# A change to a kernel

A Trainium2 kernel in Tile for eight cores. Each change is traced through the code before it is run; then its result is given, and at the end why.

## The inputs

From the reference program:

~~~python
kernel_name = 'mk_prb_d1_jaxref_r8_00089e'
~~~

The reference program's inputs, by name, type and shape, before any split over the cores:

~~~text
L0_attn_hidden_states: bfloat16 [4, 1024, 256]
L0_attn_W_in: bfloat16 [256, 4640]
L0_attn_b_in: bfloat16 [4640]
L0_attn_conv_w: bfloat16 [2560, 4]
L0_attn_conv_b: bfloat16 [2560]
L0_attn_A_log: bfloat16 [32]
L0_attn_D_param: bfloat16 [32]
L0_attn_dt_bias: bfloat16 [32]
L0_attn_norm_w: bfloat16 [2048]
L0_attn_W_out: bfloat16 [2048, 256]
L0_attn_b_out: bfloat16 [256]
L0_attn_mup_vector: bfloat16 [4640]
L0_ffn_W_router: bfloat16 [8, 256]
L0_ffn_W_sgate: bfloat16 [1, 256]
L0_ffn_Ws_gate_up: bfloat16 [256, 1408]
L0_ffn_Ws_down: bfloat16 [704, 256]
L0_ffn_We_gate_up: bfloat16 [8, 256, 352]
L0_ffn_We_down: bfloat16 [8, 176, 256]
~~~

## The kernel

This version passes the check below.

~~~python
import ml_dtypes
import numpy as np
from concourse import bass, mybir
from concourse.libnrt import (
    PhysicalAddress,
    get_dma_mask_from_physical,
    logical_to_physical_core_id,
)
ACT = mybir.ActivationFunctionType
OP = mybir.AluOpType
BF = mybir.dt.bfloat16
F32 = mybir.dt.float32
AX = mybir.AxisListType
NT = 4
T = 512
NJ = 20
NH = 32
NF = 17
BIG = 30000.0
LN88 = 4.4773368
K_SEG = 123
def input_shard_spec():
    return {"L0_attn_hidden_states": (("core_a", "core_b"), "hbm", None)}
def _consts():
    p = np.arange(128)
    ident = np.eye(128, dtype=np.float32)
    same = (p[:, None] // 64) == (p[None, :] // 64)
    upto = (same & (p[:, None] <= p[None, :])).astype(np.float32)
    after = (same & (p[:, None] > p[None, :])).astype(np.float32)
    ind = [np.repeat((p // 64 == c).astype(np.float32)[:, None], 128, 1) for c in (0, 1)]
    mean = np.zeros((128, 2, 32), np.float32)
    rows = np.zeros((128, 8, 128), np.float32)
    for u in range(2):
        mean[:, u, u] = 1.0 / 256
    for gi in range(8):
        rows[32 * (gi // 2) + gi % 2, gi, :] = 1.0
    mean, rows = mean.reshape(128, 64), rows.reshape(128, 1024)
    ones = np.ones((128, 128), np.float32)
    eye64 = (p[:, None] % 64 == np.arange(64)[None, :]).astype(np.float32)
    vc = np.zeros((128, 2, 128), np.float32)
    for j in range(1, 64):
        vc[:, :, 47 + j] = ((p % 64) == j)[:, None]
    for odd in range(2):
        for sp in range(3):
            for c in range(2):
                vc[:, odd, 111 + 6 * odd + sp * 2 + c] = (p // 64) == c
    vc = vc.reshape(128, 256)
    small = np.concatenate([ident, -upto, -after, -ind[0], -ind[1], ones, eye64, vc, mean, rows], 1)
    r = np.zeros((128, 1024), np.float32)
    col = np.arange(1024)
    for sp in range(3):
        for h in range(16):
            r[sp * 16 + h] = (col // 64) == h
    for j in range(1, 64):
        r[47 + j] = np.where(col % 64 < j, -BIG, 0.0)
    return small.astype(ml_dtypes.bfloat16), r.astype(ml_dtypes.bfloat16)
def _peer(arm, rank):
    base = arm.logical - arm.logical % 8
    pa = PhysicalAddress.from_phys(
        logical_to_physical_core_id(base + rank, arm.node_id_4), node_id=arm.node_id_4
    )
    return pa, get_dma_mask_from_physical(arm.pa.phys, pa.phys)
def kernel(tc, ins, outs):
    nc = tc.nc
    ins = {k: t[tuple(slice(None) for _ in t.shape)] for k, t in ins.items()}
    out = outs[0][:, :, :]
    x_in = ins["L0_attn_hidden_states"]
    w_in = ins["L0_attn_W_in"]
    small_np, r_np = _consts()
    small_dram = nc.inline_tensor(small_np, "cst_small")
    r_dram = nc.inline_tensor(r_np, "cst_r")
    pools = []
    def open_pool(**kw):
        cm = kw.pop("kind")(**kw)
        pool = cm.__enter__()
        pools.append(cm)
        return pool
    sb = open_pool(kind=tc.sbuf_pool, name="sb", bufs=1)
    wk = open_pool(kind=tc.sbuf_pool, name="wk", bufs=2)
    cbp_pool = open_pool(kind=tc.sbuf_pool, name="cbpool", bufs=3)
    dr = open_pool(kind=tc.tile_pool, name="dr", bufs=1, space=bass.MemoryType.DRAM)
    psum = [
        open_pool(kind=tc.psum_pool, name="half", bufs=1),
        open_pool(kind=tc.psum_pool, name="mmp", bufs=6),
    ]
    def S(shape, dt, name, tag=None):
        return sb.tile(shape, dt, name=name, tag=tag or name)
    def PB(name, dt=F32, shape=(128, 512)):
        return psum[1].tile(list(shape), dt, name=name, tag="mm")
    def PAIR(name):
        return psum[0].tile([128, 2, 512], F32, name=name, tag="pair")
    v, a, g, pe = nc.vector, nc.scalar, nc.gpsimd, nc.tensor
    zero = S([128, 256], BF, "zero")
    g.memset(zero[:], 0.0)
    eps = S([128, 1], F32, "eps")
    g.memset(eps[:], 1e-5)
    tiny = S([128, 1], F32, "tiny")
    g.memset(tiny[:], 1e-37)
    dummy = S([128, 1], F32, "dummy")
    x_sb = S([128, NT, 256], BF, "x_sb")
    nc.sync.dma_start(out=x_sb[:], in_=x_in[0].rearrange("(i p) d -> p i d", p=128))
    cst = S([128, small_np.shape[1]], BF, "cst")
    nc.sync.dma_start(out=cst[:, 0:832], in_=small_dram[:, 0:832])
    ident = cst[:, 0:128]
    upto = cst[:, 128:256]
    after = cst[:, 256:384]
    ind = [cst[:, 384:512], cst[:, 512:640]]
    ones = cst[:, 640:768]
    eye64 = cst[:, 768:832]
    vconst = cst[:, 832:1088].rearrange("p (o c) -> p o c", o=2)
    mean = cst[:, 1088:1152].rearrange("p (a b) -> p a b", a=2)
    rows = cst[:, 1152:2176].rearrange("p (a b) -> p a b", a=8)
    winx = S([128, 2, 2592], BF, "winx", "D")
    winz = S([128, 2, 2048], BF, "winz", "Z")
    wv = w_in.rearrange("(k p) c -> p k c", p=128)
    vr = S([88, 128], BF, "vr")
    nc.scalar.dma_start(out=vr[0:36, :], in_=ins["L0_attn_b_in"][0:4608].rearrange("(j p) -> j p", p=128))
    nc.scalar.dma_start(out=vr[36:72, :], in_=ins["L0_attn_mup_vector"][0:4608].rearrange("(j p) -> j p", p=128))
    nc.sync.dma_start(out=winx[:, :, 2048:2592], in_=wv[:, :, 4096:4640])
    a.activation(dummy[:], eps[:], ACT.Sqrt)
    cw = S([NJ, 512], BF, "cw")
    nc.sync.dma_start(out=cw[:], in_=ins["L0_attn_conv_w"].rearrange("(j p) k -> j (p k)", p=128))
    nc.sync.dma_start(out=vr[72:88, :], in_=ins["L0_attn_norm_w"].rearrange("(j p) -> j p", p=128))
    wr = S([9, 256], BF, "wr")
    nc.sync.dma_start(out=wr[0:8, :], in_=ins["L0_ffn_W_router"][:, :])
    nc.sync.dma_start(out=wr[8:9, :], in_=ins["L0_ffn_W_sgate"][:, :])
    hv = S([128, 5, 32], BF, "hv")
    hsrc = (
        ins["L0_attn_b_in"][4608:4640],
        ins["L0_attn_mup_vector"][4608:4640],
        ins["L0_attn_dt_bias"],
        ins["L0_attn_A_log"],
        ins["L0_attn_D_param"],
    )
    for n in range(4):
        nc.sync.dma_start(out=hv[:, n, :], in_=hsrc[n].partition_broadcast(128))
    for q in range(4):
        nc.sync.dma_start(
            out=winx[:, :, q * 512 : q * 512 + 512], in_=wv[:, :, 2048 + q * 512 : 2560 + q * 512]
        )
    cb = S([128, NJ, 64], BF, "cb")
    cbv = ins["L0_attn_conv_b"].rearrange("(j r q) -> r j q", r=2, q=64)
    for r in range(2):
        nc.sync.dma_start(out=cb[64 * r : 64 * r + 1, :, :], in_=cbv[r : r + 1, :, :])
    nc.sync.dma_start(out=cst[:, 832:2176], in_=small_dram[:, 832:2176])
    nc.sync.dma_start(out=hv[:, 4, :], in_=hsrc[4].partition_broadcast(128))
    bo = S([128, 256], BF, "bo")
    nc.sync.dma_start(out=bo[:], in_=ins["L0_attn_b_out"].partition_broadcast(128))
    wgu = S([128, 2, 2, 2112], BF, "wgu", "B")
    wg, wu = wgu[:, 0], wgu[:, 1]
    we = ins["L0_ffn_We_gate_up"]
    wsv = ins["L0_ffn_Ws_gate_up"]
    for k in range(2):
        ks = slice(k * 128, (k + 1) * 128)
        for dst, c0, s0 in ((wg, 0, 0), (wu, 176, 704)):
            nc.sync.dma_start(
                out=dst[:, k, 0:1408].rearrange("p (e c) -> p e c", e=8),
                in_=we[:, ks, c0 : c0 + 176].rearrange("e p c -> p e c"),
            )
            nc.sync.dma_start(out=dst[:, k, 1408:2112], in_=wsv[ks, s0 : s0 + 704])
    rrs = [S([128, 2, 1024], BF, "rr%d" % n) for n in range(2)]
    for n in range(2):
        for hf in range(2):
            nc.sync.dma_start(out=rrs[n][:, hf, :], in_=r_dram[:, :])
    for q in range(2):
        nc.sync.dma_start(out=winz[:, :, q * 1024 : (q + 1) * 1024], in_=wv[:, :, q * 1024 : (q + 1) * 1024])
    wd = S([128, NF, 256], BF, "wd")
    wo = S([128, 16, 256], BF, "wo")
    mv = S([128, NT, 2], F32, "mv")
    gat = dr.tile([8, NT, 128, 256], BF, name="gat")
    rstd = S([128, NT], F32, "rstd")
    xn_b = wk.tile([128, 2, NT, 256], BF, name="xn_b", tag="gt")
    xn_hi, xn_lo = xn_b[:, 0], xn_b[:, 1]
    xnT = S([128, 2, T], BF, "xnT")
    xnTl = wk.tile([128, 2, T], BF, name="xnTl", tag="rb")
    xnTh = S([128, 2, 4], BF, "xnTh")
    g.memset(xnTh[:], 0.0)
    par = S([128, 1], F32, "par")
    for i in range(NT):
        st = wk.tile([128, 6], F32, name="bst", tag="bst")
        v.bn_stats(st[:], x_sb[:, i, :])
        v.bn_aggr(mv[:, i, :], st[:])
    a.activation(rstd[:], mv[:, :, 1], ACT.Sqrt, bias=eps[:, 0:1])
    v.reciprocal(rstd[:], rstd[:])
    for i in range(NT):
        v.tensor_scalar(xn_hi[:, i, :], x_sb[:, i, :], mv[:, i, 0:1], rstd[:, i : i + 1], OP.subtract, OP.mult)
    order_eng = {mybir.EngineType.SP, mybir.EngineType.PE, mybir.EngineType.Activation, mybir.EngineType.Pool}
    man = tc.manual_schedule(engines=order_eng)
    man.__enter__()
    xf = wk.tile([128, NT, 256], F32, name="xf", tag="sq")
    for i in range(NT):
        g.tensor_scalar(xf[:, i, :], x_sb[:, i, :], mv[:, i, 0:1], rstd[:, i : i + 1], OP.subtract, OP.mult)
    g.tensor_tensor(xn_lo, xf[:], xn_hi, OP.subtract)
    warm = PB("warm")
    for _ in range(22):
        pe.matmul(warm[:, 0:256], zero[:, 0:128], zero[:], start=True, stop=True)
    def conv_taps(eng, c0, c1):
        eng.tensor_tensor(
            diag[:, c0:c1, :],
            eye64.unsqueeze(1).broadcast_to([128, c1 - c0, 64]),
            wcf[:, c0:c1].unsqueeze(2).broadcast_to([128, c1 - c0, 64]),
            OP.mult,
        )
    tp = PB("tp_hi", BF, (128, 2, T))
    for i in range(NT):
        for k in range(2):
            pe.transpose(tp[:, k, i * 128 : (i + 1) * 128], xn_hi[:, i, k * 128 : (k + 1) * 128], ident)
    v.tensor_copy(xnT[:, 0, :], tp[:, 0, :])
    a.copy(xnT[:, 1, :], tp[:, 1, :])
    vecs = S([128, 88], F32, "vecs")
    tv = PB("tv", BF, (128, 88))
    pe.transpose(tv[:], vr[:], ident[0:88, 0:88])
    v.tensor_copy(vecs[:], tv[:])
    mup = vecs[:, 36:72]
    bx = vecs[:, 16:36]
    tw = PB("tw", BF, (128, 4, NJ))
    cwk = cw[:].rearrange("j (p k) -> j k p", k=4)
    for k in range(4):
        pe.transpose(tw[:, k, :], cwk[:, k, :], ident[0:NJ, 0:NJ])
    wconv = S([128, NJ, 4], F32, "wconv")
    v.tensor_tensor(
        wconv[:].rearrange("p j k -> p k j"), tw[:], mup[:, 16:36].unsqueeze(1).broadcast_to([128, 4, NJ]), OP.mult
    )
    diag = S([128, NJ * 4, 64], BF, "diag", "C")
    wcf = wconv[:].rearrange("p j k -> p (j k)")
    xnl = S([128, 2, 4], BF, "xnl")
    v.tensor_copy(xnl[:], xnT[:, :, T - 4 : T])
    groups = [list(range(8))]
    with tc.collective(replica_groups=groups, shared_outs=[xnTh[:]], sems=1, stream="halo") as cc:
        for arm in tc.SwitchCoreId([mybir.EngineType.Pool], n=128):
            rank = arm.logical % 8
            pa, mask = _peer(arm, rank ^ 1)
            g.memset(par[:], float(rank % 2))
            if rank % 2 == 0:
                cc.remote_dma(
                    xnTh[:],
                    xnl[:],
                    remote_sem=cc.sems[0],
                    pid=pa.pnc,
                    routing_id=pa.rid,
                    dma_engine_mask=mask,
                )
            else:
                cc.wait_entry_barrier(synchronizes=[xnTh[:]])
                cc.wait_inc(cc.sems[0], bin(mask).count("1"), acquire=[xnTh[:]])
    conv_taps(v, 64, 80)
    conv_taps(g, 0, 32)
    conv_taps(g, 32, 64)
    twr = PB("twr", BF, (128, 2, 10))
    for k in range(2):
        pe.transpose(twr[:, k, 0:9], wr[:, k * 128 : (k + 1) * 128], ident[0:9, 0:9])
    wrT = S([128, 2, 10], BF, "wrT")
    v.tensor_copy(wrT[:, :, 0:9], twr[:, :, 0:9])
    bz = S([128, 16], F32, "bz")
    v.tensor_mul(bz[:], vecs[:, 0:16], mup[:, 0:16])
    xp = S([128, NJ, 516], BF, "xp", "A")
    x_tok = S([128, NT, NJ, 128], BF, "x_tok")
    def in_proj(j, on_act):
        ps = PB("inx")
        for k in range(2):
            pe.matmul(ps[:], winx[:, k, j * 128 : (j + 1) * 128], xnT[:, k, :], start=(k == 0), stop=(k == 1))
        if on_act:
            a.activation(xp[:, j, 4:516], ps[:], ACT.Identity, bias=bx[:, j : j + 1])
        else:
            v.tensor_scalar(xp[:, j, 4:516], ps[:], bx[:, j : j + 1], None, OP.add)
    for j in (16, 17, 18, 19):
        in_proj(j, j % 2)
    dps = PB("dps", F32, (128, NT, 32))
    for i in range(NT):
        for k in range(2):
            pe.matmul(
                dps[:, i, :],
                xnT[:, k, i * 128 : (i + 1) * 128],
                winx[:, k, 2560:2592],
                start=(k == 0),
                stop=(k == 1),
            )
    hb = S([128, 32], F32, "hb")
    v.tensor_tensor(hb[:], hv[:, 0, :], hv[:, 1, :], OP.mult)
    v.tensor_tensor(hb[:], hb[:], hv[:, 2, :], OP.add)
    dt = S([128, NT, 32], F32, "dt")
    bch = lambda ap: ap.unsqueeze(1).broadcast_to([128, NT, 32])
    v.tensor_tensor(dt[:], dps[:], bch(hv[:, 1, :]), OP.mult)
    v.tensor_tensor(dt[:], dt[:], bch(hb[:]), OP.add)
    a.activation(dt[:], dt[:], ACT.Softplus)
    lnd = S([128, NT, 32], F32, "lnd")
    a.activation(lnd[:], dt[:], ACT.Ln, bias=tiny[:, 0:1])
    la = S([128, NT, 32], F32, "la")
    v.tensor_tensor(la[:], lnd[:], bch(hv[:, 3, :]), OP.add)
    v.tensor_scalar(la[:], la[:], LN88, None, OP.min)
    in_proj(0, 0)
    in_proj(1, 1)
    a.activation(la[:], la[:], ACT.Exp)
    def split3(src, dsts, nm, shape):
        rem = src
        for n, d in enumerate(dsts):
            v.tensor_copy(d, rem)
            if n < 2:
                nr = wk.tile([128, 128], F32, name="rem" + nm, tag="rem")
                nrv = nr[:].rearrange("p (i h) -> p i h", i=shape)
                v.tensor_sub(nrv, rem, d)
                rem = nrv
    las = S([128, 3, NT, 32], BF, "las")
    split3(la[:], [las[:, n] for n in range(3)], "a", NT)
    for j in (2, 3):
        in_proj(j, j % 2)
    tpl = PB("tp_lo", BF, (128, 2, T))
    for k in range(2):
        for i in range(NT):
            pe.transpose(tpl[:, k, i * 128 : (i + 1) * 128], xn_lo[:, i, k * 128 : (k + 1) * 128], ident)
    v.tensor_copy(xnTl[:], tpl[:])
    for j in (4, 5, 6):
        in_proj(j, j % 2)
    rps = PB("rps", F32, (128, NT, 9))
    for i in range(NT):
        n = 0
        for src in (xnT, xnTl):
            for k in range(2):
                pe.matmul(
                    rps[:, i, :],
                    src[:, k, i * 128 : (i + 1) * 128],
                    wrT[:, k, 0:9],
                    start=(n == 0),
                    stop=(n == 3),
                )
                n += 1
    lg = S([128, NT, 9], F32, "lg")
    v.tensor_copy(lg[:], rps[:])
    mx = S([128, NT, 8], F32, "mx")
    for i in range(NT):
        v.max(mx[:, i, :], lg[:, i, 0:8])
    ex = S([128, NT, 9], F32, "ex")
    v.tensor_tensor(ex[:, :, 0:8], lg[:, :, 0:8], mx[:, :, 0:1].broadcast_to([128, NT, 8]), OP.subtract)
    v.tensor_scalar(ex[:, :, 8:9], lg[:, :, 8:9], -1.0, 80.0, OP.mult, OP.min)
    a.activation(ex[:], ex[:], ACT.Exp)
    for j in range(7, 12):
        in_proj(j, j % 2)
    sums = PB("sums", F32, (128, 4, 128))
    for m, mat in enumerate((upto, after, ind[0], ind[1])):
        for n in range(3):
            pe.matmul(
                sums[:, m, :],
                mat,
                las[:, n].rearrange("p i h -> p (i h)"),
                start=(n == 0),
                stop=(n == 2),
            )
    esum = S([128, 4, NT, 32], F32, "esum")
    a.activation(esum[:].rearrange("p m i h -> p m (i h)"), sums[:], ACT.Exp)
    sm = S([128, NT, 2], F32, "sm")
    v.tensor_reduce(sm[:, :, 0:1], ex[:, :, 0:8], AX.X, OP.add)
    v.tensor_scalar(sm[:, :, 1:2], ex[:, :, 8:9], 1.0, None, OP.add)
    v.reciprocal(sm[:], sm[:])
    cwt = S([128, NT, 10], BF, "cwt")
    msk = S([128, NT, 8], F32, "msk")
    v.tensor_tensor(msk[:], lg[:, :, 0:8], mx[:, :, 1:2].broadcast_to([128, NT, 8]), OP.is_ge)
    v.tensor_mul(msk[:], msk[:], ex[:, :, 0:8])
    v.tensor_tensor(cwt[:, :, 0:8], msk[:], sm[:, :, 0:1].broadcast_to([128, NT, 8]), OP.mult)
    v.tensor_copy(cwt[:, :, 8:9], sm[:, :, 1:2])
    for j in range(12, 16):
        in_proj(j, j % 2)
    wdec = S([128, NT, 32], BF, "wdec")
    v.tensor_tensor(wdec[:], esum[:, 1], dt[:], OP.mult)
    halo = PB("halo", F32, (128, NJ, 4))
    for j in range(NJ):
        for k in range(2):
            pe.matmul(
                halo[:, j, 0:3],
                winx[:, k, j * 128 : (j + 1) * 128],
                xnTh[:, k, 1:4],
                start=(k == 0),
                stop=(k == 1),
            )
    hal = S([128, NJ, 3], F32, "hal")
    v.tensor_tensor(hal[:], halo[:, :, 0:3], bx.unsqueeze(2).broadcast_to([128, NJ, 3]), OP.add)
    v.tensor_scalar(xp[:, :, 1:4], hal[:], par[:, 0:1], None, OP.mult)
    dec = S([128, 8, 8], F32, "dec")
    for r in range(4):
        v.tensor_copy(
            dec[32 * r : 32 * r + 32].rearrange("p (i c) g -> p c i g", c=2),
            esum[32 * r : 32 * r + 32, 2:4].rearrange("p c i (g r) -> p c i g r", r=4)[:, :, :, :, r],
        )
    dcum = S([128, 8, 8], F32, "dcum")
    g.tensor_copy(dcum[:, 1, :], dec[:, 0, :])
    for n in range(2, 8):
        g.tensor_tensor(dcum[:, n, :], dcum[:, n - 1, :], dec[:, n - 1, :], OP.mult)
    def conv_group(i, js):
        cv = PAIR("cv")
        w = len(js) * 64
        for r in range(2):
            pe.matmul(
                cv[:, r, 0:w],
                ones[64 * r : 64 * r + 1, :],
                cb[64 * r : 64 * r + 1, js[0] : js[0] + len(js), :],
                start=True,
                stop=False,
                skip_group_check=True,
            )
        for n, j in enumerate(js):
            for k in range(4):
                for r in range(2):
                    rs = slice(64 * r, 64 * r + 64)
                    pe.matmul(
                        cv[:, r, n * 64 : n * 64 + 64],
                        xp[rs, j, 1 + k + i * 128 : 129 + k + i * 128],
                        diag[rs, j * 4 + k, :],
                        start=False,
                        stop=(k == 3),
                        skip_group_check=True,
                    )
        a.activation(
            x_tok[:, i, js[0] : js[0] + len(js), :].rearrange("p j (r q) -> p j r q", r=2),
            cv[:, :, 0:w].rearrange("p r (j q) -> p j r q", q=64),
            ACT.Silu,
        )
    BC = [16, 17, 18, 19]
    conv_group(0, BC)
    cwp = PB("cwp", BF, (9, NT, 128))
    for i in range(NT):
        pe.transpose(cwp[:, i, :], cwt[:, i, 0:9], ident)
    cwT = S([9, NT, 128], BF, "cwT")
    v.tensor_copy(cwT[:], cwp[:])
    scr2 = dr.tile([9, T], BF, name="scr2")
    nc.sync.dma_start(out=scr2[:], in_=cwT[:].rearrange("e i t -> e (i t)"))
    def gate_rows(j):
        t = cbp_pool.tile([128, T], BF, name="cbc", tag="cbc")
        q = j * 128
        end = min(q + 128, 2112)
        while q < end:
            e = min(q // 176, 8)
            nxt = end if e == 8 else min(end, (e + 1) * 176)
            nc.sync.dma_start(
                out=t[q - j * 128 : nxt - j * 128, :], in_=scr2[e, :].partition_broadcast(nxt - q)
            )
            q = nxt
        return t
    hid = S([128, NF, T], BF, "hid")
    gate = {j: gate_rows(j) for j in range(3)}
    def ffn_up(j):
        m = min(128, 2112 - j * 128)
        ga = PB("ga")
        ua = PB("ua")
        for dst, w in ((ga, wg), (ua, wu)):
            for k in range(2):
                pe.matmul(dst[0:m, :], w[:, k, j * 128 : j * 128 + m], xnT[:, k, :], start=(k == 0), stop=(k == 1))
        if j not in gate:
            gate[j] = gate_rows(j) if j <= 11 else gate[11]
        cbc = gate[j]
        sg = wk.tile([128, 512], BF, name="sg", tag="sg")
        a.activation(sg[0:m, :], ga[0:m, :], ACT.Silu)
        eng = g if j % 3 == 1 and j < 12 else v
        eng.tensor_tensor(sg[0:m, :], sg[0:m, :], cbc[0:m, :], OP.mult)
        v.tensor_mul(hid[0:m, j, :], ua[0:m, :], sg[0:m, :])
    wov = ins["L0_attn_W_out"].rearrange("(j p) d -> p j d", p=128)
    wev = ins["L0_ffn_We_down"].flatten_outer_dims().rearrange("(j p) d -> p j d", p=128)
    wsd = ins["L0_ffn_Ws_down"]
    def late_load(n):
        if n < 4:
            nc.sync.dma_start(out=wo[:, 4 * n : 4 * n + 4, :], in_=wov[:, 4 * n : 4 * n + 4, :])
        elif n < 7:
            j0, j1 = 4 * (n - 4), min(4 * (n - 3), 11)
            nc.sync.dma_start(out=wd[:, j0:j1, :], in_=wev[:, j0:j1, :])
        elif n == 7:
            nc.sync.dma_start(out=wd[:, 11:16, :], in_=wsd[0:640, :].rearrange("(j p) d -> p j d", p=128))
            nc.sync.dma_start(out=wd[0:64, 16, :], in_=wsd[640:704, :])
    conv_group(1, BC)
    ffn_up(0)
    conv_group(2, BC)
    ffn_up(1)
    conv_group(3, BC)
    cum = S([128, NT, 32], F32, "cum")
    v.tensor_copy(cum[:].rearrange("p i h -> p (i h)"), sums[:, 0, :])
    vt = S([128, NT, 32], F32, "vt")
    v.tensor_sub(vt[:], lnd[:], cum[:])
    vpad = wk.tile([128, NT, 2, 128], BF, name="vpad", tag="rb")
    for i in range(NT):
        v.tensor_copy(vpad[:, i], vconst[:, i % 2].unsqueeze(1).broadcast_to([128, 2, 128]))
    vpv = vpad[:].rearrange("p i f c -> p (i f) c")
    split3(
        vt[:].rearrange("p i (f h) -> p (i f) h", f=2), [vpv[:, :, n * 16 : (n + 1) * 16] for n in range(3)], "v", 8
    )
    cs = S([128, NT, 3, 32], BF, "cs")
    split3(cum[:], [cs[:, :, n, :] for n in range(3)], "c", NT)
    lps = PB("lps", BF, (128, 8, 128))
    for u in range(8):
        pe.transpose(lps[:, u, :], vpv[:, u, :], ident)
    lt = S([128, 8, 128], BF, "lt")
    v.tensor_copy(lt[:], lps[:])
    cps = PB("cps", BF, (96, NT, 128))
    for i in range(NT):
        pe.transpose(cps[:, i, :], cs[:, i].rearrange("p n h -> p (n h)"), ident)
    cumT = S([96, NT, 128], BF, "cumT")
    v.tensor_copy(cumT[:], cps[:])
    scr = dr.tile([3, 32, NT, 2, 64], BF, name="scr")
    nc.sync.dma_start(out=scr[:].rearrange("n h i c t -> (n h) i (c t)"), in_=cumT[:])
    for i in range(NT):
        for n in range(3):
            row = 111 + 6 * (i % 2) + 2 * n
            nc.sync.dma_start(
                out=rrs[i // 2][row : row + 2].rearrange("c f (h t) -> c (f h) t", t=64),
                in_=scr[n, :, i].rearrange("h c t -> c h t"),
            )
    bc_ch = wk.tile([128, 4, T], BF, name="bc_ch", tag="gt")
    ce = S([128, NT, 8, 128], BF, "ce", "D")
    st = S([128, 9, 512], BF, "st")
    def blocks(t):
        return t.rearrange("p (b q) -> p b q", q=64)
    def per_block(t):
        return t.unsqueeze(2).broadcast_to([128, 8, 64])
    def weighted(i):
        bw = wk.tile([128, 8, 4, 32], BF, name="bw", tag="bw")
        v.tensor_tensor(
            bw[:],
            x_tok[:, i, 16:18, :].rearrange("p j (g s) -> p (j g) s", g=4).unsqueeze(2).broadcast_to([128, 8, 4, 32]),
            wdec[:, i].rearrange("p (g r) -> p g r", r=4).unsqueeze(3).broadcast_to([128, 8, 4, 32]),
            OP.mult,
        )
        return bw
    def chunk_states(i, bw):
        sp = [PB("sp0"), PB("sp1")]
        for gi in range(8):
            for r in range(4):
                h = gi * 4 + r
                for c in range(2):
                    pe.matmul(
                        sp[c][32 * r : 32 * r + 32, gi * 64 : gi * 64 + 64],
                        bw[64 * c : 64 * c + 64, gi, r, :],
                        x_tok[64 * c : 64 * c + 64, i, h // 2, (h % 2) * 64 : (h % 2) * 64 + 64],
                        start=True,
                        stop=True,
                    )
        for c in range(2):
            n = 2 * i + c
            if n == 0:
                v.tensor_copy(st[:, 1, :], sp[0][:])
            else:
                tmp = wk.tile([128, 512], F32, name="rtmp", tag="rtmp")
                g.tensor_tensor(blocks(tmp[:]), blocks(st[:, n, :]), per_block(dec[:, n, :]), OP.mult)
                v.tensor_tensor(st[:, n + 1, :], sp[c][:], tmp[:], OP.add)
    def c_rows(i):
        bp = PB("bp", BF, (128, 4, 128))
        for n in range(4):
            pe.transpose(bp[:, n, :], x_tok[:, i, 16 + n, :], ident)
        v.tensor_copy(bc_ch[:, :, i * 128 : (i + 1) * 128], bp[:])
        ct = wk.tile([128, 8, 4, 32], BF, name="ct", tag="rb")
        g.tensor_tensor(
            ct[:],
            x_tok[:, i, 18:20, :].rearrange("p j (g s) -> p (j g) s", g=4).unsqueeze(2).broadcast_to([128, 8, 4, 32]),
            esum[:, 0, i].rearrange("p (g r) -> p g r", r=4).unsqueeze(3).broadcast_to([128, 8, 4, 32]),
            OP.mult,
        )
        return ct
    def c_scaled(i, ct):
        cp = PB("cp", BF, (128, 8, 128))
        for gi in range(8):
            pe.transpose(cp[:, gi, :], ct[:, gi].rearrange("p r s -> p (r s)"), ident)
        v.tensor_copy(ce[:, i], cp[:])
    acc = S([128, NT, 256], F32, "acc")
    g.tensor_tensor(acc[:], x_sb[:], bo[:].unsqueeze(1).broadcast_to([128, NT, 256]), OP.add)
    g.memset(st[:, 0, :], 0.0)
    def fold(n):
        for j in range(2 * n, 2 * n + 2) if n >= 0 else ():
            a.activation(wo[:, j, :], wo[:, j, :], ACT.Copy, scale=vecs[:, 72 + j : 73 + j])
    cts, xws = {}, {}
    for i in range(NT):
        conv_group(i, list(range(0, 8)))
        ffn_up(3 * i + 2)
        fold(2 * i - 4)
        cts[i] = c_rows(i)
        conv_group(i, list(range(8, 16)))
        late_load(2 * i)
        ffn_up(3 * i + 3)
        fold(2 * i - 3)
        if i:
            c_scaled(i - 1, cts[i - 1])
        xws[i] = weighted(i)
        if i:
            chunk_states(i - 1, xws[i - 1])
        late_load(2 * i + 1)
        ffn_up(3 * i + 4)
    chunk_states(3, xws[3])
    sz = S([128, 16, T], BF, "sz", "A")
    def gate_z(j):
        zp = PB("zp")
        for k in range(2):
            pe.matmul(zp[:], winz[:, k, j * 128 : (j + 1) * 128], xnT[:, k, :], start=(k == 0), stop=(k == 1))
        a.activation(sz[:, j, :], zp[:], ACT.Silu, bias=bz[:, j : j + 1], scale=mup[:, j : j + 1])
    gate_z(0)
    cbh = PAIR("cbh")
    cbp = [cbh[:, 0], cbh[:, 1], PB("cbp")[:], PB("cbp")[:]]
    for i in range(NT):
        for c in range(2):
            t0 = i * 128 + c * 64
            for gh in range(2):
                for r in range(4):
                    rs = slice(32 * r, 32 * r + 32)
                    col = (i * 2 + gh) * 64
                    pe.matmul(
                        cbp[r][64 * c : 64 * c + 64, col : col + 64],
                        bc_ch[rs, gh, t0 : t0 + 64],
                        bc_ch[rs, 2 + gh, t0 : t0 + 64],
                        start=True,
                        stop=True,
                    )
    cbm = S([128, NT, 2, 4, 64], BF, "cbm")
    for r in range(4):
        v.tensor_copy(
            cbm[:, :, :, r, :],
            cbp[r].rearrange("p (i f t) -> p i f t", i=NT, f=2),
        )
    dskip = S([128, NH, 64], BF, "dskip", "C")
    v.tensor_tensor(
        dskip[:],
        eye64.unsqueeze(1).broadcast_to([128, NH, 64]),
        hv[:, 4, :].unsqueeze(2).broadcast_to([128, NH, 64]),
        OP.mult,
    )
    ffn_up(14)
    gate_z(2)
    gate_z(4)
    c_scaled(3, cts[3])
    with tc.collective(replica_groups=groups, shared_outs=[st[:]], sems=1) as cc:
        for arm in tc.SwitchCoreId([mybir.EngineType.Pool], n=128):
            rank = arm.logical % 8
            pa, mask = _peer(arm, rank ^ 1)
            if rank % 2 == 0:
                cc.remote_dma(
                    st[:, 0, :],
                    st[:, 8, :],
                    remote_sem=cc.sems[0],
                    pid=pa.pnc,
                    routing_id=pa.rid,
                    dma_engine_mask=mask,
                )
            else:
                cc.wait_entry_barrier(synchronizes=[st[:, 0, :]])
                cc.wait_inc(cc.sems[0], bin(mask).count("1"), acquire=[st[:, 0, :]])
    for n in range(1, 8):
        tmp = wk.tile([128, 512], F32, name="rtmp", tag="rtmp")
        g.tensor_tensor(blocks(tmp[:]), blocks(st[:, 0, :]), per_block(dcum[:, n, :]), OP.mult)
        g.tensor_tensor(st[:, n, :], st[:, n, :], tmp[:], OP.add)
    ffn_up(15)
    gate_z(6)
    gate_z(8)
    ffn_up(16)
    for j in (10, 12, 14):
        gate_z(j)
    for _ in range(2):
        pools.pop().__exit__(None, None, None)
    psum[:] = [
        open_pool(kind=tc.psum_pool, name="half2", bufs=2, reuse_waits="tile"),
        open_pool(kind=tc.psum_pool, name="mmp2", bufs=4, reuse_waits="tile"),
    ]
    nc.sync.dma_start(
        out=gat[:].rearrange("r i p d -> p (r i) d"), in_=zero[:].unsqueeze(1).broadcast_to([128, 32, 256])
    )
    mall = S([128, NT, NH, 64], BF, "mall", "B")
    mts = [mall[:, i] for i in range(NT)]
    def within(i, filler=()):
        filler = iter(filler)
        for qd in range(4):
            sgp = PB("sgp")
            pe.matmul(
                sgp[:],
                lt[0:K_SEG, i * 2 + qd // 2, :],
                rrs[i // 2][0:K_SEG, qd // 2, (qd % 2) * 512 : (qd % 2) * 512 + 512],
                start=True,
                stop=True,
            )
            for f in (next(filler, None),):
                if f:
                    f()
            ee = wk.tile([128, 512], BF, name="ee", tag="sg")
            a.activation(ee[:], sgp[:], ACT.Exp)
            v.tensor_tensor(
                mts[i][:, qd * 8 : qd * 8 + 8, :].rearrange("p (g r) t -> p g r t", r=4),
                ee[:].rearrange("p (g r t) -> p g r t", g=2, r=4),
                cbm[:, i, qd // 2, (qd % 2) * 2 : (qd % 2) * 2 + 2, :].unsqueeze(2).broadcast_to([128, 2, 4, 64]),
                OP.mult,
            )
    def skip(i, f, eng):
        half = lambda t: t.rearrange("p (g f h) t -> p f g h t", f=2, h=2)[:, f]
        for_m = half(mts[i])
        eng.tensor_tensor(for_m, for_m, half(dskip[:]), OP.add)
    def ffn_down(i, parts):
        fp = []
        def part(lo, hi):
            if not fp:
                fp.append(PB("fp", F32, (128, 256)))
            for j in range(lo, hi):
                m = min(128, 2112 - j * 128)
                pe.matmul(
                    fp[0][:], hid[0:m, j, i * 128 : (i + 1) * 128], wd[0:m, j, :], start=(j == 0), stop=(j == NF - 1)
                )
            if hi == NF:
                v.tensor_tensor(acc[:, i, :], fp[0][:], acc[:, i, :], OP.add)
        cuts = [NF * n // parts for n in range(parts + 1)]
        return [lambda lo=lo, hi=hi: part(lo, hi) for lo, hi in zip(cuts, cuts[1:])]
    osb = S([128, NT, 256], BF, "osb")
    def scan_half(i, f, gt, sq):
        mt = mts[i]
        yp = PAIR("yp")
        for gi in range(8):
            for hh in range(2):
                h = gi * 4 + 2 * f + hh
                for c in range(2):
                    cs_ = slice(64 * c, 64 * c + 64)
                    pe.matmul(
                        yp[64 * hh : 64 * hh + 64, c, gi * 64 : gi * 64 + 64],
                        x_tok[cs_, i, h // 2, hh * 64 : hh * 64 + 64],
                        mt[cs_, h, :],
                        start=(gi == 0),
                        stop=False,
                        skip_group_check=True,
                    )
        for c in range(2):
            for gi in range(8):
                for hh in range(2):
                    r = 2 * f + hh
                    rs = slice(32 * r, 32 * r + 32)
                    pe.matmul(
                        yp[64 * hh : 64 * hh + 64, c, gi * 64 : gi * 64 + 64],
                        st[rs, 2 * i + c, gi * 64 : gi * 64 + 64],
                        ce[rs, i, gi, c * 64 : c * 64 + 64],
                        start=False,
                        stop=True,
                        skip_group_check=True,
                    )
        gv = gt[:].rearrange("p (g f) (c t) -> p f c g t", f=2, c=2)[:, f]
        zv = sz[:, :, i * 128 : (i + 1) * 128].rearrange("p (g f) (c t) -> p f c g t", f=2, c=2)[:, f]
        v.tensor_tensor(gv, yp[:].rearrange("p c (g t) -> p c g t", t=64), zv, OP.mult)
    def square(i, f, gt, sq, eng):
        fv = lambda t: t[:].rearrange("p (g f) t -> p f g t", f=2)[:, f]
        if eng is v:
            v.tensor_mul(fv(sq), fv(gt), fv(gt))
        else:
            a.activation(fv(sq), fv(gt), ACT.Square)
    def scan_tiles(i):
        shape = [128, 16, 128]
        gt = S(shape, BF, "gt%d" % i, "rr%d" % (i - 2)) if i > 1 else wk.tile(shape, BF, name="gt", tag="gt")
        sq = wk.tile(shape, BF, name="sq", tag="sq")
        return gt, sq
    def scan_out(i):
        y = scan_tiles(i)
        return y
    def variance(i, gt, sq):
        vp = PB("vp", F32, (128, 128))
        for n in range(4):
            for q in range(4):
                pe.matmul(
                    vp[32 * q : 32 * q + 32, :], mean[:, n // 2, :], sq[:, 4 * q + n, :], start=(n == 0), stop=(n == 3)
                )
        s8 = wk.tile([128, 128], F32, name="s8", tag="s8")
        a.activation(s8[:], vp[:], ACT.Sqrt, bias=eps[:, 0:1])
        rs8 = wk.tile([128, 128], BF, name="rs8", tag="rs8")
        with nc.allow_low_precision("the factor multiplies bf16 operands"):
            v.reciprocal(rs8[:], s8[:])
        return gt, rs8
    def normalize(i, gt, rs8):
        rb = wk.tile([128, 8, 128], BF, name="rb", tag="rb")
        for q in range(2):
            rbp = PB("rbp", F32, (128, 4, 128))
            for n in range(4):
                pe.matmul(rbp[:, n, :], rows[:, 4 * q + n, :], rs8[:], start=True, stop=True)
            qs = slice(4 * q, 4 * q + 4)
            a.copy(rb[:, qs, :], rbp[:])
            gq = gt[:].rearrange("p (g f) t -> p g f t", f=2)[:, qs]
            v.tensor_tensor(gq, gq, rb[:, qs].unsqueeze(2).broadcast_to([128, 4, 2, 128]), OP.mult)
        return gt
    ov = out.rearrange("b s d -> (b s) d").rearrange("(r i p) d -> i p r d", r=8, p=128)
    def project(cc, i, yn):
        op = PB("op", F32, (128, 256))
        for j in range(16):
            pe.matmul(op[:], yn[:, j, :], wo[:, j, :], start=(j == 0), stop=(j == 15))
        v.tensor_tensor(osb[:, i, :], op[:], acc[:, i, :], OP.add)
        nc.sync.dma_start(out=ov[i][:, 0, :], in_=osb[:, i, :])
        for arm in tc.SwitchCoreId([mybir.EngineType.Pool], n=128):
            rank = arm.logical % 8
            if rank != 0:
                pa, mask = _peer(arm, 0)
                cc.remote_dma(
                    gat[rank, i],
                    osb[:, i, :],
                    remote_sem=cc.sems[i],
                    pid=pa.pnc,
                    routing_id=pa.rid,
                    dma_engine_mask=mask,
                )
            else:
                total = 0
                for src in range(1, 8):
                    base = arm.logical - rank
                    spa = logical_to_physical_core_id(base + src, arm.node_id_4)
                    total += bin(get_dma_mask_from_physical(spa, arm.pa.phys)).count("1")
                if i == 0:
                    cc.wait_entry_barrier(synchronizes=[gat[:]])
                cc.wait_inc(cc.sems[i], total, acquire=[gat[:, i]])
        nc.sync.dma_start(out=ov[i][:, 1:8, :], in_=gat[1:8, i].rearrange("r p d -> p r d"))
    with tc.collective(replica_groups=groups, shared_outs=[gat[:]], sems=NT, stream="gather") as cc:
        down = [ffn_down(i, 8 if i < 2 else 2) for i in range(NT)]
        for i in range(NT):
            within(i, down[i // 2][4 * (i % 2) : 4 * (i % 2) + 4])
            if i in (0, 2):
                skip(i // 2, 0, v)
        g.tensor_tensor(
            wo[:, 8:16, :], wo[:, 8:16, :], vecs[:, 80:88].unsqueeze(2).broadcast_to([128, 8, 256]), OP.mult
        )
        ys = [scan_tiles(i) for i in range(2)]
        for n in range(8):
            gate_z(2 * n + 1)
            if n % 2:
                if n > 3:
                    ys.append(scan_tiles(n // 2))
                scan_half(n // 2, 0, *ys[n // 2])
                skip(n // 2, 1, v)
                if n < 5:
                    skip(n // 2 + 2, 0, v)
        a.activation(dummy[:], eps[:], ACT.Sqrt)
        square(0, 0, *ys[0], a)
        scan_half(0, 1, *ys[0])
        square(0, 1, *ys[0], v)
        scan_half(1, 1, *ys[1])
        square(1, 0, *ys[1], a)
        down[2][0]()
        down[2][1]()
        square(1, 1, *ys[1], a)
        n0 = variance(0, *ys[0])
        scan_half(2, 1, *ys[2])
        n1 = variance(1, *ys[1])
        square(2, 0, *ys[2], a)
        yn0 = normalize(0, *n0)
        square(2, 1, *ys[2], a)
        scan_half(3, 1, *ys[3])
        square(3, 0, *ys[3], a)
        yn1 = normalize(1, *n1)
        square(3, 1, *ys[3], v)
        n2 = variance(2, *ys[2])
        project(cc, 0, yn0)
        yn2 = normalize(2, *n2)
        n3 = variance(3, *ys[3])
        project(cc, 1, yn1)
        down[3][0]()
        yn3 = normalize(3, *n3)
        down[3][1]()
        project(cc, 2, yn2)
        project(cc, 3, yn3)
    man.__exit__(None, None, None)
    for cm in reversed(pools):
        cm.__exit__(None, None, None)
~~~

## The check

Each version is built for the chip and then run in the instruction-level simulator with its race detector on. The run must end, and the outputs must be finite and agree with the reference within bounds. A version can fail by a data race, a semaphore race, a deadlock, NaN or inf, wrong values, a read of memory that it has not written, or a refusal by the build. The simulator fills memory that was never written with NaN and refuses most reads of bytes that still belong to an earlier tile. Tile gives a tile its slot at its first write; tiles of one tag take their slots in the order in which the code first writes them, while other ready work may be reordered; a deadlock over slots is found when the kernel is built.

## Change 1, to the kernel above

~~~diff
--- before.py
+++ after.py
@@ -113,7 +113,7 @@
     winx = S([128, 2, 2592], BF, "winx", "D")
     winz = S([128, 2, 2048], BF, "winz", "Z")
     wv = w_in.rearrange("(k p) c -> p k c", p=128)
-    vr = S([88, 128], BF, "vr")
+    vr = S([92, 128], BF, "vr")
     nc.scalar.dma_start(out=vr[0:36, :], in_=ins["L0_attn_b_in"][0:4608].rearrange("(j p) -> j p", p=128))
     nc.scalar.dma_start(out=vr[36:72, :], in_=ins["L0_attn_mup_vector"][0:4608].rearrange("(j p) -> j p", p=128))
     nc.sync.dma_start(out=winx[:, :, 2048:2592], in_=wv[:, :, 4096:4640])
@@ -121,6 +121,7 @@
     cw = S([NJ, 512], BF, "cw")
     nc.sync.dma_start(out=cw[:], in_=ins["L0_attn_conv_w"].rearrange("(j p) k -> j (p k)", p=128))
     nc.sync.dma_start(out=vr[72:88, :], in_=ins["L0_attn_norm_w"].rearrange("(j p) -> j p", p=128))
+    nc.sync.dma_start(out=vr[88:92, :], in_=ins["L0_attn_conv_b"][2048:2560].rearrange("(j p) -> j p", p=128))
     wr = S([9, 256], BF, "wr")
     nc.sync.dma_start(out=wr[0:8, :], in_=ins["L0_ffn_W_router"][:, :])
     nc.sync.dma_start(out=wr[8:9, :], in_=ins["L0_ffn_W_sgate"][:, :])
@@ -138,8 +139,8 @@
         nc.sync.dma_start(
             out=winx[:, :, q * 512 : q * 512 + 512], in_=wv[:, :, 2048 + q * 512 : 2560 + q * 512]
         )
-    cb = S([128, NJ, 64], BF, "cb")
-    cbv = ins["L0_attn_conv_b"].rearrange("(j r q) -> r j q", r=2, q=64)
+    cb = S([128, 16, 64], BF, "cb")
+    cbv = ins["L0_attn_conv_b"][0:2048].rearrange("(j r q) -> r j q", r=2, q=64)
     for r in range(2):
         nc.sync.dma_start(out=cb[64 * r : 64 * r + 1, :, :], in_=cbv[r : r + 1, :, :])
     nc.sync.dma_start(out=cst[:, 832:2176], in_=small_dram[:, 832:2176])
@@ -201,15 +202,15 @@
             wcf[:, c0:c1].unsqueeze(2).broadcast_to([128, c1 - c0, 64]),
             OP.mult,
         )
-    tp = PB("tp_hi", BF, (128, 2, T))
+    tps = [PB("tp_hi", BF, (128, T)) for _ in range(2)]
     for i in range(NT):
         for k in range(2):
-            pe.transpose(tp[:, k, i * 128 : (i + 1) * 128], xn_hi[:, i, k * 128 : (k + 1) * 128], ident)
-    v.tensor_copy(xnT[:, 0, :], tp[:, 0, :])
-    a.copy(xnT[:, 1, :], tp[:, 1, :])
-    vecs = S([128, 88], F32, "vecs")
-    tv = PB("tv", BF, (128, 88))
-    pe.transpose(tv[:], vr[:], ident[0:88, 0:88])
+            pe.transpose(tps[k][:, i * 128 : (i + 1) * 128], xn_hi[:, i, k * 128 : (k + 1) * 128], ident)
+    v.tensor_copy(xnT[:, 0, :], tps[0][:])
+    a.copy(xnT[:, 1, :], tps[1][:])
+    vecs = S([128, 92], F32, "vecs")
+    tv = PB("tv", BF, (128, 92))
+    pe.transpose(tv[:], vr[:], ident[0:92, 0:92])
     v.tensor_copy(vecs[:], tv[:])
     mup = vecs[:, 36:72]
     bx = vecs[:, 16:36]
@@ -221,7 +222,7 @@
     v.tensor_tensor(
         wconv[:].rearrange("p j k -> p k j"), tw[:], mup[:, 16:36].unsqueeze(1).broadcast_to([128, 4, NJ]), OP.mult
     )
-    diag = S([128, NJ * 4, 64], BF, "diag", "C")
+    diag = S([128, 64, 64], BF, "diag", "C")
     wcf = wconv[:].rearrange("p j k -> p (j k)")
     xnl = S([128, 2, 4], BF, "xnl")
     v.tensor_copy(xnl[:], xnT[:, :, T - 4 : T])
@@ -243,7 +244,6 @@
             else:
                 cc.wait_entry_barrier(synchronizes=[xnTh[:]])
                 cc.wait_inc(cc.sems[0], bin(mask).count("1"), acquire=[xnTh[:]])
-    conv_taps(v, 64, 80)
     conv_taps(g, 0, 32)
     conv_taps(g, 32, 64)
     twr = PB("twr", BF, (128, 2, 10))
@@ -335,6 +335,18 @@
     a.activation(ex[:], ex[:], ACT.Exp)
     for j in range(7, 12):
         in_proj(j, j % 2)
+    sm = S([128, NT, 2], F32, "sm")
+    v.tensor_reduce(sm[:, :, 0:1], ex[:, :, 0:8], AX.X, OP.add)
+    v.tensor_scalar(sm[:, :, 1:2], ex[:, :, 8:9], 1.0, None, OP.add)
+    v.reciprocal(sm[:], sm[:])
+    cwt = S([128, NT, 10], BF, "cwt")
+    msk = S([128, NT, 8], F32, "msk")
+    v.tensor_tensor(msk[:], lg[:, :, 0:8], mx[:, :, 1:2].broadcast_to([128, NT, 8]), OP.is_ge)
+    v.tensor_mul(msk[:], msk[:], ex[:, :, 0:8])
+    v.tensor_tensor(cwt[:, :, 0:8], msk[:], sm[:, :, 0:1].broadcast_to([128, NT, 8]), OP.mult)
+    v.tensor_copy(cwt[:, :, 8:9], sm[:, :, 1:2])
+    for j in (12, 13):
+        in_proj(j, j % 2)
     sums = PB("sums", F32, (128, 4, 128))
     for m, mat in enumerate((upto, after, ind[0], ind[1])):
         for n in range(3):
@@ -347,20 +359,17 @@
             )
     esum = S([128, 4, NT, 32], F32, "esum")
     a.activation(esum[:].rearrange("p m i h -> p m (i h)"), sums[:], ACT.Exp)
-    sm = S([128, NT, 2], F32, "sm")
-    v.tensor_reduce(sm[:, :, 0:1], ex[:, :, 0:8], AX.X, OP.add)
-    v.tensor_scalar(sm[:, :, 1:2], ex[:, :, 8:9], 1.0, None, OP.add)
-    v.reciprocal(sm[:], sm[:])
-    cwt = S([128, NT, 10], BF, "cwt")
-    msk = S([128, NT, 8], F32, "msk")
-    v.tensor_tensor(msk[:], lg[:, :, 0:8], mx[:, :, 1:2].broadcast_to([128, NT, 8]), OP.is_ge)
-    v.tensor_mul(msk[:], msk[:], ex[:, :, 0:8])
-    v.tensor_tensor(cwt[:, :, 0:8], msk[:], sm[:, :, 0:1].broadcast_to([128, NT, 8]), OP.mult)
-    v.tensor_copy(cwt[:, :, 8:9], sm[:, :, 1:2])
-    for j in range(12, 16):
+    for j in (14, 15):
         in_proj(j, j % 2)
     wdec = S([128, NT, 32], BF, "wdec")
     v.tensor_tensor(wdec[:], esum[:, 1], dt[:], OP.mult)
+    cwp = PB("cwp", BF, (9, NT, 128))
+    for i in range(NT):
+        pe.transpose(cwp[:, i, :], cwt[:, i, 0:9], ident)
+    cwT = S([9, NT, 128], BF, "cwT")
+    v.tensor_copy(cwT[:], cwp[:])
+    scr2 = dr.tile([9, T], BF, name="scr2")
+    nc.sync.dma_start(out=scr2[:], in_=cwT[:].rearrange("e i t -> e (i t)"))
     halo = PB("halo", F32, (128, NJ, 4))
     for j in range(NJ):
         for k in range(2):
@@ -374,6 +383,18 @@
     hal = S([128, NJ, 3], F32, "hal")
     v.tensor_tensor(hal[:], halo[:, :, 0:3], bx.unsqueeze(2).broadcast_to([128, NJ, 3]), OP.add)
     v.tensor_scalar(xp[:, :, 1:4], hal[:], par[:, 0:1], None, OP.mult)
+    bc_ch = wk.tile([128, 4, T], BF, name="bc_ch", tag="gt")
+    bc_acc = {}
+    def conv_bc(n):
+        j = 16 + n
+        eng = g if n == 3 else v
+        acc_ = wk.tile([128, T], F32, name="bca", tag="sq" if n == 3 else "rtmp")
+        eng.tensor_scalar(acc_[:], xp[:, j, 1 : 1 + T], wconv[:, j, 0:1], None, OP.mult)
+        for k in range(1, 4):
+            eng.scalar_tensor_tensor(acc_[:], xp[:, j, 1 + k : 1 + k + T], wconv[:, j, k : k + 1], acc_[:], OP.mult, OP.add)
+        bc_acc[n] = acc_
+    def silu_bc(n):
+        a.activation(bc_ch[:, n, :], bc_acc[n][:], ACT.Silu, bias=vecs[:, 88 + n : 89 + n])
     dec = S([128, 8, 8], F32, "dec")
     for r in range(4):
         v.tensor_copy(
@@ -413,15 +434,6 @@
             cv[:, :, 0:w].rearrange("p r (j q) -> p j r q", q=64),
             ACT.Silu,
         )
-    BC = [16, 17, 18, 19]
-    conv_group(0, BC)
-    cwp = PB("cwp", BF, (9, NT, 128))
-    for i in range(NT):
-        pe.transpose(cwp[:, i, :], cwt[:, i, 0:9], ident)
-    cwT = S([9, NT, 128], BF, "cwT")
-    v.tensor_copy(cwT[:], cwp[:])
-    scr2 = dr.tile([9, T], BF, name="scr2")
-    nc.sync.dma_start(out=scr2[:], in_=cwT[:].rearrange("e i t -> e (i t)"))
     def gate_rows(j):
         t = cbp_pool.tile([128, T], BF, name="cbc", tag="cbc")
         q = j * 128
@@ -463,11 +475,16 @@
         elif n == 7:
             nc.sync.dma_start(out=wd[:, 11:16, :], in_=wsd[0:640, :].rearrange("(j p) d -> p j d", p=128))
             nc.sync.dma_start(out=wd[0:64, 16, :], in_=wsd[640:704, :])
-    conv_group(1, BC)
+    for n in (3, 0, 1, 2):
+        conv_bc(n)
+    conv_group(0, list(range(0, 8)))
     ffn_up(0)
-    conv_group(2, BC)
+    silu_bc(0)
+    silu_bc(1)
+    conv_group(0, list(range(8, 16)))
+    silu_bc(2)
     ffn_up(1)
-    conv_group(3, BC)
+    silu_bc(3)
     cum = S([128, NT, 32], F32, "cum")
     v.tensor_copy(cum[:].rearrange("p i h -> p (i h)"), sums[:, 0, :])
     vt = S([128, NT, 32], F32, "vt")
@@ -500,7 +517,6 @@
                 out=rrs[i // 2][row : row + 2].rearrange("c f (h t) -> c (f h) t", t=64),
                 in_=scr[n, :, i].rearrange("h c t -> c h t"),
             )
-    bc_ch = wk.tile([128, 4, T], BF, name="bc_ch", tag="gt")
     ce = S([128, NT, 8, 128], BF, "ce", "D")
     st = S([128, 9, 512], BF, "st")
     def blocks(t):
@@ -540,8 +556,8 @@
     def c_rows(i):
         bp = PB("bp", BF, (128, 4, 128))
         for n in range(4):
-            pe.transpose(bp[:, n, :], x_tok[:, i, 16 + n, :], ident)
-        v.tensor_copy(bc_ch[:, :, i * 128 : (i + 1) * 128], bp[:])
+            pe.transpose(bp[:, n, :], bc_ch[:, n, i * 128 : (i + 1) * 128], ident)
+        v.tensor_copy(x_tok[:, i, 16:20, :], bp[:])
         ct = wk.tile([128, 8, 4, 32], BF, name="ct", tag="rb")
         g.tensor_tensor(
             ct[:],
@@ -563,11 +579,13 @@
             a.activation(wo[:, j, :], wo[:, j, :], ACT.Copy, scale=vecs[:, 72 + j : 73 + j])
     cts, xws = {}, {}
     for i in range(NT):
-        conv_group(i, list(range(0, 8)))
+        if i:
+            conv_group(i, list(range(0, 8)))
         ffn_up(3 * i + 2)
         fold(2 * i - 4)
         cts[i] = c_rows(i)
-        conv_group(i, list(range(8, 16)))
+        if i:
+            conv_group(i, list(range(8, 16)))
         late_load(2 * i)
         ffn_up(3 * i + 3)
         fold(2 * i - 3)
@@ -651,9 +669,6 @@
         open_pool(kind=tc.psum_pool, name="half2", bufs=2, reuse_waits="tile"),
         open_pool(kind=tc.psum_pool, name="mmp2", bufs=4, reuse_waits="tile"),
     ]
-    nc.sync.dma_start(
-        out=gat[:].rearrange("r i p d -> p (r i) d"), in_=zero[:].unsqueeze(1).broadcast_to([128, 32, 256])
-    )
     mall = S([128, NT, NH, 64], BF, "mall", "B")
     mts = [mall[:, i] for i in range(NT)]
     def within(i, filler=()):
@@ -774,7 +789,7 @@
             pe.matmul(op[:], yn[:, j, :], wo[:, j, :], start=(j == 0), stop=(j == 15))
         v.tensor_tensor(osb[:, i, :], op[:], acc[:, i, :], OP.add)
         nc.sync.dma_start(out=ov[i][:, 0, :], in_=osb[:, i, :])
-        for arm in tc.SwitchCoreId([mybir.EngineType.Pool], n=128):
+        for arm in tc.SwitchCoreId([mybir.EngineType.Pool, mybir.EngineType.SP], n=128):
             rank = arm.logical % 8
             if rank != 0:
                 pa, mask = _peer(arm, 0)
@@ -795,7 +810,7 @@
                 if i == 0:
                     cc.wait_entry_barrier(synchronizes=[gat[:]])
                 cc.wait_inc(cc.sems[i], total, acquire=[gat[:, i]])
-        nc.sync.dma_start(out=ov[i][:, 1:8, :], in_=gat[1:8, i].rearrange("r p d -> p r d"))
+                nc.sync.dma_start(out=ov[i][:, 1:8, :], in_=gat[1:8, i].rearrange("r p d -> p r d"))
     with tc.collective(replica_groups=groups, shared_outs=[gat[:]], sems=NT, stream="gather") as cc:
         down = [ffn_down(i, 8 if i < 2 else 2) for i in range(NT)]
         for i in range(NT):
~~~

### Trace

1. The hunks in order.
- `vr` and `vecs` grow from 88 to 92 rows or columns. A new SP load puts `conv_b[2048:2560]` in `vr[88:92]`.
- `cb` shrinks to 16 groups, `diag` to 64 matrices, and `conv_taps(v, 64, 80)` goes.
- `tp` becomes two PSUM tiles, `tps[0]` and `tps[1]`, tag "mm".
- The router softmax block moves ahead of `sums`. `in_proj` for 12 to 15 is split around it, and `cwp`, `cwT` and `scr2` move ahead of `halo`.
- `conv_bc` and `silu_bc` replace the matmul convolution for j = 16..19. They use tags "rtmp" and "sq", and `bc_ch` (tag "gt") is created earlier.
- Groups 0..15 of token tile 0 move ahead of the main loop. `c_rows` now transposes the other way.
- The zero fill of `gat` goes, SP joins the switch in `project`, and the `gat` read moves into the rank 0 arm.

2. Does `vecs[:, 88 + n]` hold the right bias? `vr[88:92]` receives 512 values as 4 rows of 128. `pe.transpose(tv[:], vr[:], ident[0:92, 0:92])` gives [128, 92], so column 88+n, partition p, is channel 2048+128n+p, which is group j = 16+n. The old `cbv` used j·128 + r·64 + q, the same channel. Columns 0..87 keep their meaning, so `fold` at 72+j and `vecs[:, 80:88]` are untouched.

3. Are the reduced tables indexed out of range? The `conv_group` calls left use j from 0 to 15. The last tap index is 15·4+3 = 63, inside 64; `cb` is sliced up to 8+8 = 16. `conv_taps(g, 0, 32)` and `(g, 32, 64)` fill all 64. `dskip` on tag "C" needs 32·64·2 = 4096 bytes, below 8192.

4. Two `tps` tiles are 1 KiB each in separate banks. The loop writes four 128-column blocks into each, all columns. VectorE reads one and ScalarE the other, so the Trainium skill's PSUM rule against two engines meeting on one bank and quadrant has nothing left to catch here.

5. The moved softmax block reads `ex`, `lg`, `mx`, all produced before `in_proj(7..11)`. `cwt` is written in columns 0..8 before `cwp` transposes `cwt[:, i, 0:9]`. `scr2` is stored before any `gate_rows`. PSUM "mm" has six slots: `sums` (held until the `cum` copy), inx14, inx15, `cwp`, `halo`, `ga`. `ua` reuses a slot whose reader (an in_proj evacuation) comes earlier, so nothing closes a loop.

6. Convolution arithmetic. The old tap k read `xp[rs, j, 1 + k + i * 128 : ...]` with `diag[.., j*4+k]` = eye × `wconv[j,k]`. The new one reads `xp[:, j, 1 + k : 1 + k + T]` with `wconv[:, j, k]`. The last tap ends at 4+512 = 516, the width of `xp`. Columns 1..3 come from the halo multiply and 4..515 from `in_proj`, so every byte read has a writer. Accumulation is in F32 SBUF, from a bf16 input and an F32 [128,1] scalar. Tap 0 is a plain `tensor_scalar`, so `acc_` is fully written before it is read.

7. Engine operands. On VectorE both SBUF tensor inputs start at partition 0, so the different-quadrant hang the Trainium skill describes cannot arise. On Pool, `scalar_tensor_tensor` has only SBUF operands and each core reads its own 16 partitions. Whether this builder offers that op on Pool the Trainium skill does not say; it stays a residual risk.

8. Can tag "rtmp" deadlock? It has two slots. Calls run n = 3 (tag "sq"), 0, 1, 2. `bca` 0 and 1 take both slots; `bca` 2 needs `bca` 0 released, after `silu_bc(0)`. ScalarE order is conv_group A, sg0, silu0, silu1, conv_group B, silu2, sg1, silu3. Before silu0 ScalarE needs only PE results: group A from `xp`, `diag`, `cb`, and `ga` from `wg`, `xnT`. Neither needs VectorE work after `bca` 2 begins. So silu0 runs, slot 0 frees, `bca` 2 proceeds, then silu2. `order_eng` omits VectorE, so sg0's multiply may also go first. The next `rtmp` tiles are written in `chunk_states`, after these. No cycle.

9. Tag "sq": `xf` slot 0 (4096 bytes), `bca` 3 slot 1 (2048), then `sq` tiles in scan order; `bca` 3 is released by silu3, long before. Tag "gt": `xn_b`, `bc_ch`, then `gt` 0 and 1, the same sequence as before. `gt` 0 replaces `xn_b` and `gt` 1 replaces `bc_ch`, whose last readers are the `cbp` matmuls.

10. Layout after the change. `bc_ch[:, n, t]` is channel by token, n = 0,1 for B and 2,3 for C. In `c_rows(i)` the four transposes give token by channel, copied to `x_tok[:, i, 16:20, :]`. `ct` reads 18:20 after that, and `weighted(i)` reads 16:18 later in trip i. The `cbp` matmuls read `bc_ch[rs, gh]` and `bc_ch[rs, 2 + gh]` as before. For i = 0 both conv groups have run; for i = 3 they run inside the loop before `chunk_states(3)`. All 20 groups are filled each trip.

11. `gat` without the fill. Who writes what rank 0 reads? `gat[1:8, i]` receives `cc.remote_dma(gat[rank, i], ...)` from ranks 1..7. Rank 0 waits `cc.wait_inc(cc.sems[i], total, acquire=[gat[:, i]])`, where `total` sums mask bits of all seven senders and each i has its own semaphore. `gat[0]` is never read. Ranks 1..7 no longer read `gat`, since the read sits in the `else`. So no NaN is read.

12. Is the SP read ordered after the Pool wait? Both are inside the same arm, and `acquire=[gat[:, i]]` names the bytes the SP DMA reads, so Tile has a dependency to turn into a wait; SP belongs to the switch's engines. The senders' first write waits on entry, and with the fill gone rank 0 has no earlier `gat` access to race. `gat`'s tag has one tile. SP stalls on rank 0 for each gather, but Pool's waits need only remote senders, whose `osb` does not depend on rank 0 after entry. No cycle.

13. On ranks 1..7 output rows 1:8 are now unwritten. Formerly they got zeros there, which could not equal a gathered result, so those ranks' copies could not have been compared in the passing version. A finiteness test over every rank would still object; the printed lines do not show one.

14. Space shrinks: `diag` by 2048 bytes, `cb` by 512, against a few bytes in `vecs`. The forecast is a pass. The riskiest new access is rank 0's SP read of `gat`, closed by `acquire=[gat[:, i]]` in the same arm. Lesser doubts are the Pool op's legality and the unwritten rows on other ranks.

Verdict before the run: it passes the check (chance of passing: 69 in 100).

### Result

The version was refused by the build.

~~~text
ValueError: I-843: Engine Pool is invalid for TensorScalarPtr instruction. Must be DVE. A scalar_tensor_tensor runs only on the Vector engine (DVE), and the compiler refuses the program. Use nc.vector.scalar_tensor_tensor
~~~

## Trying a fix

The build allows a TensorScalarPtr instruction of this form only on DVE and names Pool as the offender. `for n in (3, 0, 1, 2)` calls `conv_bc(3)` first; there `eng = g if n == 3 else v` selects Pool, and the taps k = 1, 2, 3 call `eng.scalar_tensor_tensor`. Steps 7 and 14 left this legality open. The other three groups already use VectorE, and the remaining Pool calls are `tensor_scalar`, `tensor_tensor`, `tensor_copy` and `memset`, so no second place has the slip. A repair has to give group 3 a legal multiply and add. Changing the engine choice does that and keeps `acc_`, its tags and the direct convolution; splitting each tap on Pool would also need scratch room for the product.

~~~diff
--- before.py
+++ after.py
@@ -388,5 +388,5 @@
     def conv_bc(n):
         j = 16 + n
-        eng = g if n == 3 else v
+        eng = v
         acc_ = wk.tile([128, T], F32, name="bca", tag="sq" if n == 3 else "rtmp")
         eng.tensor_scalar(acc_[:], xp[:, j, 1 : 1 + T], wconv[:, j, 0:1], None, OP.mult)
~~~

All twelve tap instructions now go to VectorE, so the named refusal cannot recur. No tile or byte is added: group 3 keeps its slot of tag "sq", and group 2 still waits in "rtmp" only for `silu_bc(0)`, which needs no result of group 2 or 3. The remaining risk is a fault that the early refusal hid, chiefly the SP arm in `project`, the removed fill of `gat`, or the unwritten output rows on ranks 1 to 7. A pass is more likely than not. Chance of passing: 75 in 100.

The patched version passed the check.

The run confirms that the version builds and passes with group 3 on VectorE; it was not run on a chip. The patch cures the fault for the check and moves group 3's work from Pool to VectorE. "All twelve tap instructions" miscounts: there are sixteen, four `tensor_scalar` and twelve `scalar_tensor_tensor`. Splitting each tap of group 3 into a multiply and an add on Pool is another possible mend.

## Why change 1 failed

The deciding rule, that `scalar_tensor_tensor` runs only on the Vector engine, comes from the build's message. Before the change nothing could break it: the kernel convolved groups 16 to 19 with matmuls on the TensorEngine and used no `scalar_tensor_tensor` on any engine. The patch keeps the same four-tap F32 sum and changes only the engine, so the check is met and not stepped round.

On a chip. The build refuses this version, so no program exists and nothing reaches a chip.

The trace in hindsight. Step 7 met the exact operation and left it as "a residual risk"; step 14 then placed it among "Lesser doubts", below the `gat` read. The printed code showed that the pairing was new: the passing kernel has no `scalar_tensor_tensor` anywhere, and gives Pool no compute ops but `memset`, `tensor_scalar`, `tensor_tensor` and `tensor_copy`. An engine and opcode pair without precedent deserved first rank.

Step 12 also errs where it speaks of "the Pool wait" and says "Pool's waits need only remote senders": `cc.wait_inc` by default executes nothing and holds no engine, and this core's later accesses to `gat[:, i]` wait for the count. That SP stalls on rank 0 is true, because the SP read of `gat[1:8, i]` is such an access. The step's ordering conclusion for that read stands, since it is inside the arm and on the acquired bytes. Step 13's unwritten rows on other ranks remain in the patched version, which passed, so they are not a second fault under this check.

To carry over. When a change selects the engine by a variable, expand it for each trip and check every opcode on every engine it can name. A fused op such as `scalar_tensor_tensor` reaching Pool, with no use of that pair in the passing code, should be ranked first.
